# First full version of the two-layer graph kernel: hand-synchronised five-engine pipeline with batch staging, attention scores, aggregation and batch norm

A Trainium2 kernel in raw Bass, reviewed for correctness before it was run.

## The reference

~~~python
import numpy as np
import jax
import jax.numpy as jnp
def _softmax(x, axis=-1):
    return jax.nn.softmax(x, axis=axis)
def _gelu(x):
    return jax.nn.gelu(x, approximate=True)
def _silu(x):
    return jax.nn.silu(x)
def _sigmoid(x):
    return jax.nn.sigmoid(x)
def _layernorm(x, axis=-1, eps=1e-05):
    m = jnp.mean(x, axis=axis, keepdims=True)
    v = jnp.var(x, axis=axis, keepdims=True)
    return (x - m) / jnp.sqrt(v + eps)
def _scatter_add(tgt, idx, src, axis=0):
    return tgt.at[idx].add(src)
def _segment_sum(src, seg, n):
    return jax.ops.segment_sum(src, seg, n)
kernel_name = 'mk_adj_seq_d2_adj_r2_4c0839'
def setup_inputs(seed: int=0):
    np.random.seed(seed)
    _w = jnp.asarray
    def _rec_inputs():
        import jax
        import jax.numpy as jnp
        _gk = jax.random.key(seed)
        x = -0.0005207 + 1.001 * jax.random.normal(jax.random.fold_in(_gk, 1), (8, 2048, 128), jnp.float32)
        _a = jax.random.bernoulli(jax.random.fold_in(_gk, 2), 0.000976562, (8, 2048, 2048))
        _a = jnp.logical_or(_a, jnp.swapaxes(_a, -1, -2))
        _a = jnp.logical_or(_a, jnp.eye(2048, dtype=bool))
        _af = _a.astype(jnp.float32)
        _af = _af * jax.random.uniform(jax.random.fold_in(_gk, 3), (8, 2048, 2048), jnp.float32, 0.05, 1)
        adj = _af
        return (x, adj)
    x, adj = _rec_inputs()
    def _L0_gnn_setup():
        import jax, jax.numpy as jnp
        import numpy as np
        ALPHA = 0.2
        key = jax.random.key(seed)
        ks = jax.random.split(key, 6)
        B, N, F_IN, F_OUT = (4, 2048, 128, 128)
        return {'input': jax.random.normal(ks[0], (B, N, F_IN), dtype=jnp.float32), 'adj': jax.random.uniform(ks[1], (B, N, N), dtype=jnp.float32), 'W': jax.random.normal(ks[2], (F_IN, F_OUT), dtype=jnp.float32) * (np.sqrt(2.0) / np.sqrt(F_IN)), 'a1': jax.random.normal(ks[3], (F_OUT, 1), dtype=jnp.float32) * 0.1, 'a2': jax.random.normal(ks[4], (F_OUT, 1), dtype=jnp.float32) * 0.1, 'bias': jax.random.normal(ks[5], (N, F_OUT), dtype=jnp.float32) * 0.02}
    _L0_gnn_all = _L0_gnn_setup()
    _L0_gnn_in = {k: v for k, v in _L0_gnn_all.items() if k in ('W', 'a1', 'a2', 'bias')}
    del _L0_gnn_all
    def _L1_gnn_setup():
        import jax, jax.numpy as jnp
        import numpy as np
        BN_EPS = 1e-05
        key = jax.random.key(seed)
        k1, k2, k3, k4 = jax.random.split(key, 4)
        B, N, F = (4, 2048, 128)
        x = jax.random.normal(k1, (B, N, F), dtype=jnp.float32)
        adj = jax.random.uniform(k2, (B, N, N), dtype=jnp.float32)
        W = jax.random.normal(k3, (F, F), dtype=jnp.float32) * (1.0 / np.sqrt(F))
        b = jax.random.normal(k4, (F,), dtype=jnp.float32) * 0.01
        gamma = jnp.ones((F,), dtype=jnp.float32)
        beta = jnp.zeros((F,), dtype=jnp.float32)
        return {'x': x, 'adj': adj, 'W': W, 'b': b, 'gamma': gamma, 'beta': beta}
    _L1_gnn_all = _L1_gnn_setup()
    _L1_gnn_in = {k: v for k, v in _L1_gnn_all.items() if k in ('W', 'b', 'gamma', 'beta')}
    del _L1_gnn_all
    return {'x': x, 'adj': adj, 'L0_gnn_W': _L0_gnn_in['W'], 'L0_gnn_a1': _L0_gnn_in['a1'], 'L0_gnn_a2': _L0_gnn_in['a2'], 'L0_gnn_bias': _L0_gnn_in['bias'], 'L1_gnn_W': _L1_gnn_in['W'], 'L1_gnn_b': _L1_gnn_in['b'], 'L1_gnn_gamma': _L1_gnn_in['gamma'], 'L1_gnn_beta': _L1_gnn_in['beta']}
def reference(x, adj, L0_gnn_W, L0_gnn_a1, L0_gnn_a2, L0_gnn_bias, L1_gnn_W, L1_gnn_b, L1_gnn_gamma, L1_gnn_beta):
    import jax
    import jax.numpy as jnp
    def _L0_gnn_ref(input, adj, W, a1, a2, bias):
        import jax, jax.numpy as jnp
        import numpy as np
        ALPHA = 0.2
        h = jnp.einsum('bnf,fo->bno', input, W)
        f1 = h @ a1
        f2 = h @ a2
        e = f1 + jnp.swapaxes(f2, 1, 2)
        e = jnp.where(e >= 0, e, ALPHA * e)
        attention = jax.nn.softmax(adj * e, axis=1)
        h_prime = jnp.einsum('bij,bjo->bio', attention, h) + bias[None, :, :]
        return h_prime + input
    def _L1_gnn_ref(x, adj, W, b, gamma, beta):
        import jax, jax.numpy as jnp
        import numpy as np
        BN_EPS = 1e-05
        support = jnp.einsum('bnd,df->bnf', x, W) + b
        y = jnp.einsum('bnm,bmf->bnf', adj, support)
        mean = jnp.mean(y, axis=(0, 1))
        var = jnp.mean(jnp.square(y - mean), axis=(0, 1))
        y = (y - mean) * jax.lax.rsqrt(var + BN_EPS) * gamma + beta
        y = jax.nn.relu(y)
        return y + x
    x = _L0_gnn_ref(x, adj, L0_gnn_W, L0_gnn_a1, L0_gnn_a2, L0_gnn_bias)
    x = _L1_gnn_ref(x, adj, L1_gnn_W, L1_gnn_b, L1_gnn_gamma, L1_gnn_beta)
    return x
_drawn_inputs = setup_inputs
def setup_inputs(seed=0):
    import zlib
    import numpy as np
    out = dict(_drawn_inputs(seed))
    spreads = {'L1_gnn_gamma': (1.0, 0.2), 'L1_gnn_beta': (0.0, 0.1)}
    factors = {'L0_gnn_bias': 2.853, 'L1_gnn_b': 8.0}
    for name, (base, spread) in spreads.items():
        noise = np.random.default_rng([zlib.crc32(name.encode()), seed]).standard_normal(out[name].shape)
        drawn = base * np.exp(spread * noise) if base else spread * noise
        out[name] = jnp.asarray(drawn.astype(out[name].dtype))
    for name, factor in factors.items():
        out[name] = (out[name] * factor).astype(out[name].dtype)
    return out
~~~

## The kernel

A first version; none has passed the check yet.

The kernel runs attention and graph convolution for eight batches in a transposed layout, so the softmax over nodes lies along the free axis and both aggregations are plain matmuls. Adjacency tiles stay in 18 SBUF slots: layer 1 of one batch interleaves with layer 0 of the next, and each freed slot is refilled at once. During batch 0 the kernel also computes the f1/f2 columns of all batches from staged x tiles, turns f1 into rows through the tensor engine and stores them in DRAM for broadcast. Batch norm statistics are gathered per chunk, and a final pass normalises, applies relu and adds the residual.

~~~python
from contextlib import ExitStack
import concourse.bass as bass
from concourse import mybir
F32 = mybir.dt.float32
ALU = mybir.AluOpType
ACT = mybir.ActivationFunctionType
ALPHA = 0.2
BN_EPS = 1e-5
P = 128
FA1, FA2, FB2 = range(3)
SCRATCH = 1024
class Batch:
    def __init__(self, n, half, par):
        self.n, self.half, self.par = n, half, par
    def next(self):
        return Batch(self.n + 1, self.half if self.par == 0 else self.half + 1, 1 - self.par)
    def prev(self):
        return Batch(self.n - 1, self.half if self.par == 1 else self.half - 1, 1 - self.par)
def build(nc, adjT, xT, biasT, W, WT, a12, W1, b1, gamma, beta, outT):
    B, F, N = xT.shape
    NT = N // P
    CH = 512
    NC = N // CH
    TC = CH // P
    PRE = 2
    SLOTS = NT + PRE
    ER = 4
    SIGMA = list(range(PRE, NT - 2)) + [1, NT - 2, NT - 1, 0]
    assert F == P and B == 8 and NT == 16 and sorted(SIGMA) == list(range(NT))
    def slot_of(par, t):
        return NT + t if (par and t < PRE) else t
    X_STAGE = {0: slot_of(1, 0), 1: slot_of(1, 1), **{b: NT + 1 - b for b in range(2, B)}}
    STAGED = set(X_STAGE.values())
    with ExitStack() as ctx:
        def sb(name, shape):
            return ctx.enter_context(nc.sbuf_tensor(name, shape, F32))
        def sem(name):
            return ctx.enter_context(nc.semaphore(name))
        f1_rows = nc.dram_tensor("f1_rows", [B, N], F32, kind="Internal").ap()
        xp_dram = nc.dram_tensor("xp_dram", [B, P, N], F32, kind="Internal").ap()
        y_dram = nc.dram_tensor("y_dram", [B, P, N], F32, kind="Internal").ap()
        slots = [sb(f"adj_slot{s}", [P, N]) for s in range(SLOTS)]
        scores = [sb(f"scores{e}", [P, N]) for e in range(ER)]
        f1_all = sb("f1_all", [P, N])
        region = [sb("region_even", [P, N]), sb("region_odd", [P, N])]
        bias_sb = sb("bias_sb", [P, N])
        hz = [sb(f"hz{e}", [P, P]) for e in range(ER)]
        w_sb = sb("w_sb", [P, P])
        w1_sb = sb("w1_sb", [P, P])
        b1_sb = sb("b1_sb", [P, P])
        wt_sb = sb("wt_sb", [P, P])
        a12_sb = sb("a12_sb", [P, 2])
        wa_sb = sb("wa_sb", [P, 3])
        ident = sb("ident", [P, P])
        f12 = sb("f12", [P, B, NT, 3])
        f1_row = sb("f1_row", [NT, P])
        mx = sb("mx", [P, ER])
        neg_mx = sb("neg_mx", [P, ER])
        zsum = sb("zsum", [P, ER])
        rz = sb("rz", [P, ER])
        stats = sb("stats", [P, B, NC, 6])
        mv = sb("mv", [P, 2])
        gb = sb("gb", [P, 2])
        eps = sb("eps", [P, 1])
        bn = sb("bn", [P, 4])
        acc0 = [ctx.enter_context(nc.psum_tensor(f"acc0_{c}", [P, CH], F32)) for c in range(NC)]
        acc1 = [ctx.enter_context(nc.psum_tensor(f"acc1_{c}", [P, CH], F32)) for c in range(NC)]
        slot_loaded = [sem(f"slot_loaded{s}") for s in range(SLOTS)]
        wt_loaded, w_loaded, w1_loaded = sem("wt_loaded"), sem("w_loaded"), sem("w1_loaded")
        a12_loaded, b1_loaded, bias_loaded = sem("a12_loaded"), sem("b1_loaded"), sem("bias_loaded")
        gb_loaded = sem("gb_loaded")
        f1_stored, f1_loaded = sem("f1_stored"), sem("f1_loaded")
        x_loaded = [sem(f"x_loaded{c}") for c in range(NC)]
        xp_stored = [sem(f"xp_stored{c}") for c in range(NC)]
        y_stored = [sem(f"y_stored{c}") for c in range(NC)]
        out_stored = sem("out_stored")
        wa_mm, f_mm, f_turned = sem("wa_mm"), sem("f_mm"), sem("f_turned")
        h_mm, sup_mm = sem("h_mm"), sem("sup_mm")
        l0_tile, l0_chunk = sem("l0_tile"), sem("l0_chunk")
        l1_tile, l1_chunk = sem("l1_tile"), sem("l1_chunk")
        relu_out, exp_done = sem("relu_out"), sem("exp_done")
        h_out, y_out, sqrt_done, relu_done = sem("h_out"), sem("y_out"), sem("sqrt_done"), sem("relu_done")
        wa_out, f_out, row_out = sem("wa_out"), sem("f_out"), sem("row_out")
        leaky_done, score_begun = sem("leaky_done"), sem("score_begun")
        max_done, neg_done, rz_done = sem("max_done"), sem("neg_done"), sem("rz_done")
        xp_done, sup_out, stats_done = sem("xp_done"), sem("sup_out"), sem("stats_done")
        eps_set, mv_done, bn_done, sum_done = sem("eps_set"), sem("mv_done"), sem("bn_done"), sem("sum_done")
        ident_set, hz_done, xb_done = sem("ident_set"), sem("hz_done"), sem("xb_done")
        def cols(c):
            return slice(c * CH, (c + 1) * CH)
        def tile_cols(t):
            return slice(t * P, (t + 1) * P)
        def adj_value(bt, t):
            if t == 0:
                return 16 * (bt.half + 1 + bt.par)
            if t < PRE:
                return 16 * (bt.n + 1)
            return 16 * (bt.n + 1 + (t in STAGED))
        def wait_l0(eng, bt, t):
            if t == NT - 1:
                eng.wait_ge(l0_chunk, NC * (bt.n + 1))
            else:
                eng.wait_ge(l0_tile, (NT - 1) * bt.n + t + 1)
        def wait_l1(eng, bt, k):
            if k == NT - 1:
                eng.wait_ge(l1_chunk, NC * (bt.n + 1))
            else:
                eng.wait_ge(l1_tile, (NT - 1) * bt.n + k + 1)
        def wait_ring(eng, bt, t):
            if t >= ER:
                wait_l0(eng, bt, t - ER)
            elif not is_first(bt):
                wait_l0(eng, bt.prev(), t - ER + NT)
        def is_first(bt):
            return isinstance(bt.n, int) and bt.n == 0
        def is_last(bt):
            return isinstance(bt.n, int) and bt.n == B - 1
        def steps(eng, step):
            step(Batch(0, 0, 0))
            with eng.Fori(0, (B - 2) // 2) as i:
                step(Batch(2 * i + 1, i, 1))
                step(Batch(2 * i + 2, i + 1, 0))
            step(Batch(B - 1, (B - 1) // 2, 1))
        loads = [(y_dram, b, "y") for b in range(B - 1)]
        order = [x for b in range(B - 1) for x in (("y", b), ("xp", b))] + [("xp", B - 1)]
        places = list(range(PRE)) + [slot_of(1, t) for t in SIGMA]
        place = dict(zip(order, places))
        earlier = {s: 0 for s in range(SLOTS)}
        for b in range(B):
            for t in range(NT):
                earlier[slot_of(b % 2, t)] += 1
        for s in STAGED:
            earlier[s] += 1
        for b in range(2, B):
            earlier[slot_of(b % 2, 1)] += 1
        block = ctx.enter_context(nc.Block())
        @block.sync
        def _(sp):
            def load_adj(bt, t):
                s = slot_of(bt.par, t)
                sp.dma_start(slots[s][:, :], adjT[bt.n, tile_cols(t), :]).then_inc(slot_loaded[s], 16)
            def load_x(b, s):
                sp.dma_start(slots[s][:, :], xT[b]).then_inc(slot_loaded[s], 16)
            def load_residual(bt, c):
                sp.wait_ge(hz_done, NT * bt.n + TC * (c + 1))
                sp.dma_start(region[bt.par][:, cols(c)], xT[bt.n][:, cols(c)]).then_inc(x_loaded[c], 16)
            def store_xp(bt):
                for c in range(NC):
                    sp.wait_ge(xp_done, NC * bt.n + c + 1)
                    sp.dma_start(xp_dram[bt.n][:, cols(c)], region[bt.par][:, cols(c)]).then_inc(xp_stored[c], 16)
            def step(bt):
                nx = bt.next()
                if is_first(bt):
                    for k in range(NT):
                        if k + 1 < B:
                            load_x(k + 1, X_STAGE[k + 1])
                        if k + 1 >= NT:
                            continue
                        t = k + 1
                        if t in STAGED:
                            sp.wait_ge(f_mm, NT + 1 - t + 1)
                        load_adj(bt, t)
                    sp.wait_ge(h_mm, NC)
                    load_adj(nx, 0)
                    for c in range(NC):
                        load_residual(bt, c)
                else:
                    pv = bt.prev()
                    for k, t in enumerate(SIGMA):
                        wait_l1(sp, pv, k)
                        if t >= PRE:
                            load_adj(bt, t)
                        elif not is_last(bt):
                            if t == 1:
                                load_x(nx.n, slot_of(nx.par, 1))
                            else:
                                load_adj(nx, 0)
                        if k == 7:
                            load_residual(bt, 0)
                        if k == 11:
                            load_residual(bt, 1)
                        if k == 14:
                            load_residual(bt, 2)
                    load_residual(bt, 3)
                    for c in range(NC):
                        sp.wait_ge(y_out, NC * pv.n + c + 1)
                        sp.dma_start(y_dram[pv.n][:, cols(c)], region[pv.par][:, cols(c)]).then_inc(y_stored[c], 16)
                if not is_last(bt):
                    sp.wait_ge(h_mm, NC * (nx.n + 1))
                    load_adj(nx, 1)
                store_xp(bt)
            sp.dma_start(wt_sb[:, :], WT).then_inc(wt_loaded, 16)
            sp.dma_start(a12_sb[:, :], a12).then_inc(a12_loaded, 16)
            load_x(0, X_STAGE[0])
            sp.dma_start(w_sb[:, :], W).then_inc(w_loaded, 16)
            load_adj(Batch(0, 0, 0), 0)
            sp.dma_start(w1_sb[:, :], W1).then_inc(w1_loaded, 16)
            sp.dma_start(b1_sb[:, :], b1.partition_broadcast(P)).then_inc(b1_loaded, 16)
            sp.dma_start(bias_sb[:, :], biasT).then_inc(bias_loaded, 16)
            sp.dma_start(gb[:, 0:1], gamma).then_inc(gb_loaded, 16)
            sp.dma_start(gb[:, 1:2], beta).then_inc(gb_loaded, 16)
            steps(sp, step)
            for c in range(NC):
                sp.wait_ge(y_stored[c], 16 * (B - 1))
                sp.wait_ge(xp_stored[c], 16 * B)
            for n, (what, b) in enumerate(order):
                if n >= PRE:
                    wait_l1(sp, Batch(B - 1, (B - 1) // 2, 1), n - PRE)
                s = place[what, b]
                src = y_dram if what == "y" else xp_dram
                sp.dma_start(slots[s][:, :], src[b]).then_inc(slot_loaded[s], 16)
            for b in [B - 1, *range(B - 1)]:
                n = 0 if b == B - 1 else b + 1
                sp.wait_ge(sum_done, n + 1)
                sp.dma_start(outT[b], slots[place["xp", b]][:, :]).then_inc(out_stored, 16)
            sp.wait_ge(out_stored, 16 * B)
        @block.tensor
        def _(pe):
            def f_columns(b):
                pe.wait_ge(slot_loaded[X_STAGE[b]], 16)
                if b == 0:
                    pe.wait_ge(wa_out, 2)
                else:
                    pe.wait_ge(f_out, b)
                for t in range(NT):
                    mm = pe.matmul(acc1[0][:, 3 * t:3 * t + 3], slots[X_STAGE[b]][:, tile_cols(t)], wa_sb[:, :],
                                   start=True, stop=True)
                mm.then_inc(f_mm, 1)
            def turn_f1(b):
                pe.wait_ge(f_out, b + 1)
                if b == 0:
                    pe.wait_ge(ident_set, 2)
                else:
                    pe.wait_ge(row_out, b)
                pe.transpose(acc1[1][0:NT, 0:P], f12[:, b, :, FA1], ident[:, :]).then_inc(f_turned, 1)
            def make_h(bt, x, banks):
                for c in range(NC):
                    if not isinstance(bt.n, int) or bt.n >= 2:
                        pe.wait_ge(y_out, NC * (bt.n - 2) + c + 1)
                    for q in range(TC):
                        mm = pe.matmul(banks[c][:, tile_cols(q)], x[:, tile_cols(TC * c + q)], w_sb[:, :],
                                       start=True, stop=True)
                    mm.then_inc(h_mm, 1)
            def layer0(bt, t, support=False):
                e = t % ER
                pe.wait_ge(exp_done, NT * bt.n + t + 1)
                pe.wait_ge(hz_done, NT * bt.n + t + 1)
                for c in range(NC):
                    if t == 0 and is_first(bt):
                        pe.wait_ge(h_out, c + 1)
                    elif t == 0:
                        pe.wait_ge(sup_out, NC * (bt.n - 1) + c + 1)
                    mm = pe.matmul(acc0[c][:, :], hz[e][:, :], scores[e][:, cols(c)],
                                   start=(t == 0), stop=(t == NT - 1))
                    if t == NT - 1:
                        mm.then_inc(l0_chunk, 1)
                        if c >= 2:
                            make_support(bt, c - 2)
                if t < NT - 1:
                    mm.then_inc(l0_tile, 1)
                else:
                    for c in range(NC - 2, NC):
                        make_support(bt, c)
            def make_support(bt, c):
                pe.wait_ge(xp_done, NC * bt.n + c + 1)
                for q in range(TC):
                    mm = pe.matmul(acc0[c][:, tile_cols(q)], region[bt.par][:, tile_cols(TC * c + q)], w1_sb[:, :],
                                   start=True, stop=True)
                mm.then_inc(sup_mm, 1)
            def layer1(bt, k, last=False):
                t = SIGMA[k]
                if k == 0 or t % TC == 0:
                    pe.wait_ge(sup_out, NC * bt.n + t // TC + 1)
                for c in range(NC):
                    if k == 0 and not last:
                        pe.wait_ge(h_out, NC * (bt.n + 1) + c + 1)
                    elif k == 0:
                        pe.wait_ge(y_out, NC * (bt.n - 1) + c + 1)
                    mm = pe.matmul(acc1[c][:, :], region[bt.par][:, tile_cols(t)],
                                   slots[slot_of(bt.par, t)][:, cols(c)], start=(k == 0), stop=(k == NT - 1))
                    if k == NT - 1:
                        mm.then_inc(l1_chunk, 1)
                if k < NT - 1:
                    mm.then_inc(l1_tile, 1)
            def step(bt):
                nx = bt.next()
                ahead = 0
                for t in range(NT):
                    if is_first(bt):
                        if t + 1 < B:
                            f_columns(t + 1)
                    else:
                        while ahead < min(t + 2 if t >= 2 else t + 1, NT):
                            layer1(bt.prev(), ahead)
                            ahead += 1
                    if t == NT - 1 and not is_last(bt):
                        if is_first(bt):
                            pe.wait_ge(f_out, B)
                            pe.wait_ge(row_out, B)
                            pe.wait_ge(slot_loaded[X_STAGE[1]], 16)
                        else:
                            pe.wait_ge(slot_loaded[slot_of(nx.par, 1)], 16 * nx.n)
                        make_h(nx, slots[slot_of(nx.par, 1)], acc1)
                    layer0(bt, t)
                    if is_first(bt) and t + 1 < B:
                        turn_f1(t + 1)
            pe.wait_ge(wt_loaded, 16)
            pe.wait_ge(a12_loaded, 16)
            pe.matmul(acc1[2][:, 0:2], wt_sb[:, :], a12_sb[:, :], start=True, stop=True).then_inc(wa_mm, 1)
            f_columns(0)
            turn_f1(0)
            pe.wait_ge(w_loaded, 16)
            make_h(Batch(0, 0, 0), slots[X_STAGE[0]], acc0)
            pe.wait_ge(w1_loaded, 16)
            steps(pe, step)
            for k in range(NT):
                layer1(Batch(B - 1, (B - 1) // 2, 1), k, last=True)
        @block.scalar
        def _(act):
            def store_f1(b):
                act.wait_ge(row_out, b + 1)
                act.dma_start(f1_rows[b].rearrange("(t p) -> t p", p=P), f1_row[:, :]).then_inc(f1_stored, 16)
            def load_f1(bt):
                act.wait_ge(f1_stored, 16 * B if not is_first(bt) else 16)
                act.dma_start(f1_all[:, :], f1_rows[bt.n].partition_broadcast(P)).then_inc(f1_loaded, 16)
            def positive_part(bt, t):
                if t == 0:
                    act.wait_ge(f1_loaded, 16 * (bt.n + 1))
                if t == 0 and is_first(bt):
                    act.wait_ge(f_out, 1)
                wait_ring(act, bt, t)
                act.activation(scores[t % ER][:, :], f1_all[:, :], ACT.Relu, scale=(1 - ALPHA) / ALPHA,
                               bias=f12[:, bt.n, t, FB2:FB2 + 1]).then_inc(relu_out, 1)
            def exp(bt, t):
                e = t % ER
                act.wait_ge(neg_done, NT * bt.n + t + 1)
                act.activation(scores[e][:, :], scores[e][:, :], ACT.Exp, bias=neg_mx[:, e:e + 1],
                               accum_out=zsum[:, e:e + 1]).then_inc(exp_done, 1)
            def h_from_psum(bt, banks):
                for c in range(NC):
                    act.wait_ge(h_mm, NC * bt.n + c + 1)
                    if not isinstance(bt.n, int) or bt.n >= 2:
                        act.wait_ge(y_stored[c], 16 * (bt.n - 1))
                        act.wait_ge(stats_done, NC * (bt.n - 2) + c + 1)
                    act.copy(region[bt.par][:, cols(c)], banks[c][:, :]).then_inc(h_out, 1)
            def y_from_psum(bt):
                wait_l1(act, bt, NT - 1)
                for c in range(NC):
                    act.copy(region[bt.par][:, cols(c)], acc1[c][:, :]).then_inc(y_out, 1)
            def step(bt):
                nx = bt.next()
                for t in range(NT):
                    exp(bt, t)
                    if t + 2 < NT:
                        positive_part(bt, t + 2)
                    if is_first(bt) and t + 1 < B:
                        store_f1(t + 1)
                if not is_last(bt):
                    act.wait_ge(leaky_done, NT * nx.n)
                    load_f1(nx)
                    positive_part(nx, 0)
                    positive_part(nx, 1)
                if not is_first(bt):
                    y_from_psum(bt.prev())
                if not is_last(bt):
                    h_from_psum(nx, acc1)
            first = Batch(0, 0, 0)
            store_f1(0)
            load_f1(first)
            h_from_psum(first, acc0)
            positive_part(first, 0)
            positive_part(first, 1)
            steps(act, step)
            y_from_psum(Batch(B - 1, (B - 1) // 2, 1))
            act.wait_ge(mv_done, 1)
            act.wait_ge(eps_set, 1)
            act.activation(bn[:, 0:1], mv[:, 1:2], ACT.Sqrt, bias=eps[:, 0:1]).then_inc(sqrt_done, 1)
            act.wait_ge(bn_done, 4)
            for b in [B - 1, *range(B - 1)]:
                if b == B - 1:
                    y = region[b % 2]
                else:
                    s = place["y", b]
                    act.wait_ge(slot_loaded[s], 16 * (earlier[s] + 1))
                    y = slots[s]
                act.activation(y[:, :], y[:, :], ACT.Relu, scale=bn[:, 2:3], bias=bn[:, 3:4]).then_inc(relu_done, 1)
        @block.vector
        def _(dve):
            def f_from_psum(b):
                dve.wait_ge(f_mm, b + 1)
                dve.tensor_copy(f12[:, b, :, :], acc1[0][:, 0:3 * NT]).then_inc(f_out, 1)
            def row_from_psum(b):
                dve.wait_ge(f_turned, b + 1)
                if b:
                    dve.wait_ge(f1_stored, 16 * b)
                dve.tensor_copy(f1_row[:, :], acc1[1][0:NT, 0:P]).then_inc(row_out, 1)
            def score(bt, t):
                e, s = t % ER, slot_of(bt.par, t)
                dve.wait_ge(relu_out, NT * bt.n + t + 1)
                dve.scalar_tensor_tensor(out=scores[e][:, :], in0=scores[e][:, :], scalar=f12[:, bt.n, t, FA2:FA2 + 1],
                                         in1=f1_all[:, :], op0=ALU.add, op1=ALU.add).then_inc(leaky_done, 1)
                dve.wait_ge(leaky_done, NT * bt.n + t + 1)
                dve.wait_ge(slot_loaded[s], adj_value(bt, t))
                dve.sem_inc(score_begun, 1)
                dve.tensor_tensor_reduce(scores[e][:, :], scores[e][:, :], slots[s][:, :], 1.0, NEG_BIG,
                                         ALU.mult, ALU.max, mx[:, e:e + 1]).then_inc(max_done, 1)
                dve.wait_ge(max_done, NT * bt.n + t + 1)
                dve.tensor_scalar(neg_mx[:, e:e + 1], mx[:, e:e + 1], -1.0, None, ALU.mult).then_inc(neg_done, 1)
            def recip(bt, t):
                e = t % ER
                dve.wait_ge(exp_done, NT * bt.n + t + 1)
                wait_hz(bt, t)
                dve.reciprocal(rz[:, e:e + 1], zsum[:, e:e + 1]).then_inc(rz_done, 1)
            def wait_hz(bt, t):
                if not (is_first(bt) and t < ER):
                    dve.wait_ge(hz_done, NT * bt.n + t - ER + 1)
            def y_stats(bt):
                for c in range(NC):
                    dve.wait_ge(y_out, NC * bt.n + c + 1)
                    dve.bn_stats(stats[:, bt.n, c, :], region[bt.par][:, cols(c)]).then_inc(stats_done, 1)
            def make_xp(bt, c):
                dve.wait_ge(l0_chunk, NC * bt.n + c + 1)
                dve.wait_ge(xb_done, NC * bt.n + c + 1)
                dve.tensor_tensor(region[bt.par][:, cols(c)], acc0[c][:, :], region[bt.par][:, cols(c)],
                                  ALU.add).then_inc(xp_done, 1)
            def support_from_psum(bt, c):
                dve.wait_ge(sup_mm, NC * bt.n + c + 1)
                dve.wait_ge(xp_stored[c], 16 * (bt.n + 1))
                dve.tensor_tensor(region[bt.par][:, cols(c)].rearrange("p (t f) -> p t f", f=P),
                                  acc0[c][:, :].rearrange("p (t f) -> p t f", f=P),
                                  b1_sb[:, :].unsqueeze(1).to_broadcast([P, TC, P]), ALU.add).then_inc(sup_out, 1)
            def step(bt):
                nx = bt.next()
                for t in range(NT):
                    if t > 0 or is_first(bt):
                        score(bt, t)
                    if is_first(bt) and t + 1 < B:
                        f_from_psum(t + 1)
                    if t > 0:
                        recip(bt, t - 1)
                    if is_first(bt) and t + 1 < B:
                        row_from_psum(t + 1)
                recip(bt, NT - 1)
                if not is_first(bt):
                    y_stats(bt.prev())
                if not is_last(bt):
                    score(nx, 0)
                for c in range(NC + 1):
                    if c < NC:
                        make_xp(bt, c)
                    if c > 0:
                        support_from_psum(bt, c - 1)
            dve.memset(eps[:, :], BN_EPS).then_inc(eps_set, 1)
            dve.wait_ge(wa_mm, 1)
            dve.tensor_scalar(wa_sb[:, FA1:FA2 + 1], acc1[2][:, 0:2], ALPHA, None, ALU.mult).then_inc(wa_out, 1)
            dve.tensor_scalar(wa_sb[:, FB2:FB2 + 1], acc1[2][:, 1:2], 1 - ALPHA, None, ALU.mult).then_inc(wa_out, 1)
            f_from_psum(0)
            row_from_psum(0)
            dve.wait_ge(b1_loaded, 16)
            steps(dve, step)
            y_stats(Batch(B - 1, (B - 1) // 2, 1))
            dve.wait_ge(stats_done, NC * B)
            dve.bn_aggr(mv[:, :], stats[:, :, :, :].rearrange("p b c s -> p (b c s)")).then_inc(mv_done, 1)
            dve.wait_ge(gb_loaded, 32)
            dve.wait_ge(sqrt_done, 1)
            dve.reciprocal(bn[:, 1:2], bn[:, 0:1]).then_inc(bn_done, 1)
            dve.wait_ge(bn_done, 1)
            dve.tensor_tensor(bn[:, 2:3], gb[:, 0:1], bn[:, 1:2], ALU.mult).then_inc(bn_done, 1)
            dve.wait_ge(bn_done, 2)
            dve.tensor_tensor(bn[:, 0:1], mv[:, 0:1], bn[:, 2:3], ALU.mult).then_inc(bn_done, 1)
            dve.wait_ge(bn_done, 3)
            dve.tensor_tensor(bn[:, 3:4], gb[:, 1:2], bn[:, 0:1], ALU.subtract).then_inc(bn_done, 1)
            for n, b in enumerate([B - 1, *range(B - 1)]):
                s = place["xp", b]
                y = region[b % 2] if b == B - 1 else slots[place["y", b]]
                dve.wait_ge(slot_loaded[s], 16 * (earlier[s] + 1))
                dve.wait_ge(relu_done, n + 1)
                dve.tensor_tensor(slots[s][:, :], slots[s][:, :], y[:, :], ALU.add).then_inc(sum_done, 1)
        @block.gpsimd
        def _(pool):
            def scale_h(bt, t):
                e = t % ER
                pool.wait_ge(rz_done, NT * bt.n + t + 1)
                if t % TC == 0:
                    pool.wait_ge(h_out, NC * bt.n + t // TC + 1)
                wait_ring(pool, bt, t)
                pool.tensor_tensor(hz[e][:, :], region[bt.par][:, tile_cols(t)],
                                   rz[:, e:e + 1].to_broadcast([P, P]), ALU.mult).then_inc(hz_done, 1)
            def add_bias(bt, c):
                pool.wait_ge(x_loaded[c], 16 * (bt.n + 1))
                pool.tensor_tensor(region[bt.par][:, cols(c)], region[bt.par][:, cols(c)],
                                   bias_sb[:, cols(c)], ALU.add).then_inc(xb_done, 1)
            def step(bt):
                for t in range(NT):
                    scale_h(bt, t)
                    if t == NT - 4 and not is_first(bt):
                        add_bias(bt, 0)
                for c in range(0 if is_first(bt) else 1, NC):
                    add_bias(bt, c)
            pool.memset(ident[:, :], 0.0).then_inc(ident_set, 1)
            pool.wait_ge(ident_set, 1)
            pool.affine_select(out=ident[:, :], in_=ident[:, :], compare_op=ALU.not_equal, fill=1.0,
                               base=0, pattern=[[-1, P]], channel_multiplier=1).then_inc(ident_set, 1)
            pool.wait_ge(bias_loaded, 16)
            steps(pool, step)
NEG_BIG = -3.4028234663852886e38
def kernel(x, adj, L0_gnn_W, L0_gnn_a1, L0_gnn_a2, L0_gnn_bias, L1_gnn_W, L1_gnn_b, L1_gnn_gamma, L1_gnn_beta):
    import numpy as np
    import concourse.bacc as bacc
    from concourse.bass_utils import run_bass_kernel_spmd
    def lay(a):
        return np.ascontiguousarray(a)
    x, adj, W = np.asarray(x), np.asarray(adj), np.asarray(L0_gnn_W)
    arrays = {
        "adjT": lay(adj.transpose(0, 2, 1)),
        "xT": lay(x.transpose(0, 2, 1)),
        "biasT": lay(np.asarray(L0_gnn_bias).T),
        "W": lay(W),
        "WT": lay(W.T),
        "a12": lay(np.concatenate([np.asarray(L0_gnn_a1), np.asarray(L0_gnn_a2)], axis=1)),
        "W1": lay(L1_gnn_W),
        "b1": lay(L1_gnn_b),
        "gamma": lay(np.asarray(L1_gnn_gamma).reshape(-1, 1)),
        "beta": lay(np.asarray(L1_gnn_beta).reshape(-1, 1)),
    }
    nc = bacc.Bacc("TRN2", target_bir_lowering=False, num_devices=1, dynamic_dma_scratch_size=SCRATCH)
    args = [nc.dram_tensor(name, a.shape, F32, kind="ExternalInput").ap() for name, a in arrays.items()]
    out = nc.dram_tensor("outT", arrays["xT"].shape, F32, kind="ExternalOutput").ap()
    build(nc, *args, out)
    r = run_bass_kernel_spmd(nc, [arrays], core_ids=[0])
    return np.ascontiguousarray(np.asarray(r.results[0]["outT"]).transpose(0, 2, 1))
~~~

## The check

The check is the build for the chip, then a run in the instruction-level simulator with its race detector on. The run must end, and the outputs must be finite and agree with the reference within bounds. The ways it can end:

A. it passes
B. a data race: two accesses to the same memory (SBUF, PSUM or DRAM) that nothing orders, a PSUM bank conflict among them
C. a semaphore race: a wait that different increments can meet, or an increment or clear that is not ordered with a wait and can change what the wait sees
D. deadlock or hang: instructions wait on each other for ever, whether the build finds the cycle, the simulator stops, or the run times out
E. NaN or inf turns up in an output or on the way
F. wrong values: finite, but they differ from the reference by more than the check allows
G. a read of memory that was never written or still holds another tile's data, or an access out of bounds
H. the build refuses the kernel: no space, an operand or instruction that the hardware rules do not allow, or a check of the builder such as low-precision accumulation
I. the chip stops the program with an error

## The review, before the run

**Engine order in batch 0 (least trusted).** Only this step mixes the f1 side work into the score pipeline, so its in-order waits need tracing.

The vector engine at t=0 runs `score(bt, 0)`, then `f_from_psum(1)`. It skips `recip` because of `if t > 0`. Next comes `row_from_psum(1)`, which blocks on `dve.wait_ge(f_turned, b + 1)`, a wait for 2. `recip(bt, 0)` is issued only at t=1, behind that wait.

The tensor engine has one `f_turned` increment from `turn_f1(0)` in the prologue. At t=0 it runs `f_columns(1)`, then `layer0(bt, 0)`, and only then `turn_f1(1)`, which gives the second increment.

`layer0(bt, 0)` begins with `pe.wait_ge(exp_done, 1)` and `pe.wait_ge(hz_done, 1)` (values substituted). The first is met. `hz_done` comes only from `scale_h(bt, 0)`, which waits `rz_done` ≥ 1. `rz_done` comes only from `recip`.

The circle is: `row_from_psum(1)` needs `turn_f1(1)`; that sits behind `layer0(0, 0)`; that needs `scale_h(0)`; that needs `recip(0)`; that sits behind `row_from_psum(1)`. No other increment of `f_turned`, `rz_done` or `hz_done` exists. The scalar engine then stops in `store_f1(1)` on `row_out` ≥ 2. SP stops at t=10 on `f_mm` ≥ 8, with `f_mm` at 2. Every engine is stuck in the first trip.

**Could something fail earlier?**
- SBUF: 26 buffers of 8 KiB make 208 KiB. The small ones add about 7.4 KiB, giving 215.4 KiB. That is under 224 KiB less the 1 KiB scratch requested.
- PSUM: `acc0` and `acc1` take exactly eight 2 KiB banks. About 73 semaphores are used, under the 256 on the core, of which some are reserved.
- `f_from_psum` copies a `[P, 48]` view into a `[P, 16, 3]` view. Element counts agree, but a strict shape check in the builder would refuse it. This is the main build doubt.
- Prologue memory order holds. `wa_sb` is read after `wa_out` ≥ 2, and `ident` after `ident_set` ≥ 2. `acc1[0]` is rewritten after `f_out` ≥ b, and `f1_all` is loaded after `f1_stored` ≥ 16.
- Several `start=True` matmuls in one bank write disjoint columns and never accumulate afterwards. By the Trainium skill's PSUM page, the flag clears bits and not data, so this is safe.

**Later trips, had they run.**
- Score ring: `wait_ring` holds relu and `scale_h` until layer 0 of tile t−4 is done. `zsum`, `neg_mx` and `rz` follow by the same chain and `wait_hz`.
- `slot_loaded` counts: slot 16 receives x(0) and then adj(1,0), and `adj_value` gives 32. Slot 1 receives adj(0,1), x(2), adj(2,1), and the value is 48. Slot 17 for x(3) is awaited at 16·3. All agree.
- Staged slots: t=15 waits `f_mm` ≥ 3 (batch 2), and t=10 waits ≥ 8 (batch 7). Both are right.
- Steady state: tile t≥2 of batch n needs `layer1(prev, t-2)` or, for t=14 and 15, `layer1(prev, t-1)`. The tensor engine issues each before `layer0(n, t)`. `recip(bt, t-1)` has no turn wait in front of it after batch 0, so the circle belongs to batch 0 alone.
- `make_h` into `acc1` waits `y_out` of the batch two back. `h_from_psum` waits `y_stored` and `stats_done` before reusing the region.
- `f1_all` is reloaded after `leaky_done` covers the whole batch, which also covers the relu reads through `relu_out`.
- `score_begun` is incremented and never awaited; it is harmless.

**Numerics.** 0.2u + 0.8·relu(u) is the leaky function, and the scale 4 on 0.2·f1 gives 0.8·f1. The row maximum is subtracted before the exponential. The batch norm bias is beta − mean·scale. No fault found.

**Chances.** A 2%, B 3%, C 1%, D 85%, E 1%, F 1%, G 1%, H 5%, I 1%.

Forecast: D.

## The result

The version deadlocked.

~~~text
DeadlockException: Deadlock detected!
simulate(): machine quiescent with 5 timeline(s) still parked — deadlock:
  core 0 I-1811: parked on SemWait { wait: SyncWait { sync_type: semaphore, id: 157, ant_name: Some("row_out"), wait_mode: sem_ge_imm, wait_value: Some(2), wait_reg: None }, receive_overhead_ns: 4 }
  core 0 I-2585: parked on SemWait { wait: SyncWait { sync_type: semaphore, id: 142, ant_name: Some("f_turned"), wait_mode: sem_ge_imm, wait_value: Some(2), wait_reg: None }, receive_overhead_ns: 11 }
  core 0 I-3868: parked on SemWait { wait: SyncWait { sync_type: semaphore, id: 162, ant_name: Some("rz_done"), wait_mode: sem_ge_imm, wait_value: Some(1), wait_reg: None }, receive_overhead_ns: 8 }
  core 0 I-714: parked on SemWait { wait: SyncWait { sync_type: semaphore, id: 171, ant_name: Some("hz_done"), wait_mode: sem_ge_imm, wait_value: Some(1), wait_reg: None }, receive_overhead_ns: 12 }
  core 0 I-79: parked on SemWait { wait: SyncWait { sync_type: semaphore, id: 141, ant_name: Some("f_mm"), wait_mode: sem_ge_imm, wait_value: Some(8), wait_reg: None }, receive_overhead_ns: 0 }
  Core 0: DVE waits for PE, PE waits for PL, PL waits for DVE.
  The program has branches, so an instruction said to be still to come may never run.
  Core 0: DVE is stuck at I-2585 (EventSemaphore, just before kernel.py:396): f_turned (Sem142) is 1 and must be >= 2. PE I-724 (Matmult, kernel.py:235) would add 1, but comes 6 instructions after I-714, where PE is stuck; 6 more instructions would add to it.
  Core 0: PE is stuck at I-714 (EventSemaphore, just before kernel.py:253): hz_done (Sem171) is 0 and must be >= 1. PL I-3869 (TensorTensor, kernel.py:487) would add 1, but comes 1 instruction after I-3868, where PL is stuck; 63 more instructions would add to it.
  Core 0: PL is stuck at I-3868 (EventSemaphore, just before kernel.py:487): rz_done (Sem162) is 0 and must be >= 1. DVE I-2598 (Reciprocal, kernel.py:413) would add 1, but comes 8 instructions after I-2585, where DVE is stuck; 63 more instructions would add to it.
  Core 0: SP is stuck at I-79 (DMACopy, kernel.py:141): f_mm (Sem141) is 2 and must be >= 8. PE I-742 (Matmult, kernel.py:226) would add 1, but comes 23 instructions after I-714, where PE is stuck; 5 more instructions would add to it.
  Core 0: ACT is stuck at I-1811 (DMACopy, kernel.py:322): row_out (Sem157) is 1 and must be >= 2. DVE I-2586 (TensorCopy, kernel.py:396) would add 1, but comes 1 instruction after I-2585, where DVE is stuck; 6 more instructions would add to it.
~~~

## The repair

A later version passed the same check. Against the failing version:

~~~diff
--- before.py
+++ after.py
@@ -353,8 +353,8 @@
                     exp(bt, t)
                     if t + 2 < NT:
                         positive_part(bt, t + 2)
-                    if is_first(bt) and t + 1 < B:
-                        store_f1(t + 1)
+                    if is_first(bt) and 1 <= t < B:
+                        store_f1(t)
                 if not is_last(bt):
                     act.wait_ge(leaky_done, NT * nx.n)
                     load_f1(nx)
@@ -434,12 +434,12 @@
                 for t in range(NT):
                     if t > 0 or is_first(bt):
                         score(bt, t)
-                    if is_first(bt) and t + 1 < B:
-                        f_from_psum(t + 1)
                     if t > 0:
                         recip(bt, t - 1)
                     if is_first(bt) and t + 1 < B:
-                        row_from_psum(t + 1)
+                        f_from_psum(t + 1)
+                    if is_first(bt) and 1 <= t < B:
+                        row_from_psum(t)
                 recip(bt, NT - 1)
                 if not is_first(bt):
                     y_stats(bt.prev())
~~~

## Which parts matter

Each of these was run through the same check:

- only the part of the repair at lines 356 to 357 (from `if is_first(bt) and t + 1 < B:`) of the failing version: deadlocked, as before
- only the part of the repair at lines 437 to 438 (from `if is_first(bt) and t + 1 < B:`) of the failing version: deadlocked, as before
- only the part of the repair at lines 442 to 442 (from `row_from_psum(t + 1)`) of the failing version: failed with a data race ("RaceCondition: Single-core race (core 0) / WRITE(f12) without proper synchronization with prior op WRITE(f12) which is DVE instruction #10, but this WRITE is only synchronized with DVE instructions through #8. / Prior Instruction I-2583 : DVE TensorCopy wait:S[f_mm]>=2 out=[dt.float32@f12_set+48:[[384, 128], [1, 48]]] in=[dt.float32@acc1_0_set:[[512, 128], [1, 48]]]  update:S[f_out]++1")
- the repair without its part at lines 356 to 357 (from `if is_first(bt) and t + 1 < B:`) of the failing version: passed the check
- the repair without its part at lines 437 to 438 (from `if is_first(bt) and t + 1 < B:`) of the failing version: failed with a data race ("RaceCondition: Single-core race (core 0) / WRITE(f12) without proper synchronization with prior op WRITE(f12) which is DVE instruction #10, but this WRITE is only synchronized with DVE instructions through #8. / Prior Instruction I-2583 : DVE TensorCopy wait:S[f_mm]>=2 out=[dt.float32@f12_set+48:[[384, 128], [1, 48]]] in=[dt.float32@acc1_0_set:[[512, 128], [1, 48]]]  update:S[f_out]++1")
- the repair without its part at lines 442 to 442 (from `row_from_psum(t + 1)`) of the failing version: deadlocked, as before

## Why

Each engine runs its own stream in order, so the fault is an ordering circle in batch 0 between the f1 side work and the score pipeline.

**Code order, with B = 8 and NT = 16.**
- DVE, trip t=0: `score(bt, 0)`, `f_from_psum(1)`, no `recip` because of `if t > 0`, then `row_from_psum(1)`. Trip t=1: `score(bt, 1)`, `f_from_psum(2)`, `recip(bt, 0)`.
- PE, trip t=0: `f_columns(1)`, `layer0(bt, 0)`, `turn_f1(1)`. Trip t=1 begins with `f_columns(2)`.
- Pool: in `scale_h(bt, 0)`, the wait on `rz_done` stands before the multiply that increments `hz_done`.

**The circle.** `row_from_psum(1)` waits for `f_turned` ≥ 2. The prologue's `turn_f1(0)` gave one, and the second comes from `turn_f1(1)`. That stands behind `layer0(bt, 0)` on PE, which waits for `hz_done` ≥ 1. Pool would give it after `rz_done` ≥ 1, which comes from `recip(bt, 0)`. On DVE that stands behind `row_from_psum(1)`. The tool reports the same: "DVE waits for PE, PE waits for PL, PL waits for DVE."

SP and ACT are victims. SP's wait at t=10 is `NT + 1 - t + 1` = 8, and `f_mm` is 2 from `f_columns(0)` and `f_columns(1)`. ACT waits in `store_f1(1)` for `row_out` ≥ 2. Nothing in the circle waits for either.

**The repair.** In `step` on DVE, `recip(bt, t - 1)` moves ahead of `f_from_psum(t + 1)`, and the row copy becomes `row_from_psum(t)` for `1 <= t < B`. At t=1 DVE now runs `score(1)`, `recip(0)`, `f_from_psum(2)`, `row_from_psum(1)`. `recip(0)` releases Pool, then `layer0(bt, 0)`, `turn_f1(1)` and `f_columns(2)`, which meet the `f_mm` and `f_turned` waits that follow on DVE. This removes the circle itself; it does not merely silence the check.

Moving `f_from_psum` behind `recip` matters by the code. At t=1 in the failing order, `f_from_psum(2)` waits for `f_mm` ≥ 3. Its producer `f_columns(2)` is behind `layer0(bt, 0)`, which needs `recip(bt, 0)`, and that stands behind `f_from_psum(2)`. This is a second circle, hidden by the first.

**What the part runs decide.**
- Without the ACT part (lines 356 to 357) the check passes, so `store_f1(t)` is not needed for the cure. ACT has already issued `exp(bt, 0)` when it stops at `store_f1(1)`. The relu for tile 1 was done in the prologue, so DVE reaches `row_from_psum(1)` without further help from ACT. The ACT part alone deadlocks.
- The same run shows that the two DVE parts together suffice.
- Lines 437 to 438 alone only delete `f_from_psum(t + 1)`. `row_from_psum(1)` still waits at t=0, so the deadlock stays.
- Line 442 alone, or the repair without lines 437 to 438, leaves `f_from_psum(t + 1)` in the loop twice. The second copy writes the same `f12` columns with nothing ordering it after the first. The message names I-2583, which waits `f_mm` ≥ 2 and writes at offset 48, that is, batch 1 (16·3 columns). This race comes from splitting the repair and is not a fault of the first version.

**Not settled.** No run moved the row copy while keeping a single `f_from_psum` in its old place, so the second circle is read from the code and not run. What the ACT part changes in time is not shown.

## On a chip

Yes: the waits can never be met whatever the timing, so the chip would hang until the execution timeout. This rests on the code's in-order streams and on the Trainium skill's page on debugging hangs, which lists an unsatisfiable set of semaphore waits as a cause; no chip run is shown.

## The review in hindsight

The forecast and the cause were right. The deciding step was to write down the DVE order for t=0 beside the PE order, and to see that "`recip(bt, 0)` is issued only at t=1, behind that wait." From there the review followed `f_turned`, `hz_done` and `rz_done` to a closed circle. The predicted values for the side victims, SP at `f_mm` ≥ 8 with 2 and ACT at `row_out` ≥ 2, match the tool's output.

There is one real gap. The review named only `row_from_psum(1)` as an obstacle in front of `recip(bt, 0)`. Its remark that "the circle belongs to batch 0 alone" is true, but batch 0 holds two circles. At t=1 `f_from_psum(2)` also stands before `recip(bt, 0)` and waits for `f_mm` ≥ 3, whose producer `f_columns(2)` is behind `layer0(bt, 0)`. Carrying the DVE trace through t=1, past `score(bt, 1)` to `f_from_psum(2)`, would have shown it. A fix built on the review's circle alone, delaying only the row copy, would by the code still hang (not run).

The build doubt over the `[P, 48]` to `[P, 16, 3]` copy is closed: the program built and reached the simulator, and that copy appears in a race message.

## What to carry to other kernels

When side work is woven into an in-order pipeline, write out the first two trips of every engine. For each wait, check that its producer does not depend on something later in the waiter's own stream. After finding one circle, go on past it, because a second wait in front of the same instruction can keep the hang alive. When a repair moves a line, testing only its insertion leaves the line in twice, and a failure that the duplicate causes says nothing about whether the move was needed.
